# A change to a kernel

A Trainium2 kernel in Tile for eight cores. Each change is traced through the code before it is run; then its result is given, and at the end why.

## The reference

~~~python
import numpy as np
import jax
import jax.numpy as jnp
def _softmax(x, axis=-1):
    return jax.nn.softmax(x, axis=axis)
def _gelu(x):
    return jax.nn.gelu(x, approximate=True)
def _silu(x):
    return jax.nn.silu(x)
def _sigmoid(x):
    return jax.nn.sigmoid(x)
def _layernorm(x, axis=-1, eps=1e-05):
    m = jnp.mean(x, axis=axis, keepdims=True)
    v = jnp.var(x, axis=axis, keepdims=True)
    return (x - m) / jnp.sqrt(v + eps)
def _scatter_add(tgt, idx, src, axis=0):
    return tgt.at[idx].add(src)
def _segment_sum(src, seg, n):
    return jax.ops.segment_sum(src, seg, n)
kernel_name = 'mk_adj_ffn_d1_adj_r2_b4f3a0'
def setup_float32(seed: int=0):
    np.random.seed(seed)
    _w = jnp.asarray
    def _rec_inputs():
        import jax
        import jax.numpy as jnp
        _gk = jax.random.key(0)
        x = -0.0002928 + 1 * jax.random.normal(jax.random.fold_in(_gk, 1), (3327, 256), jnp.float32)
        _a = jax.random.bernoulli(jax.random.fold_in(_gk, 2), 0.00480914, (3327, 3327))
        _af = _a.astype(jnp.float32)
        adj = _af
        return (x, adj)
    x, adj = _rec_inputs()
    def _L0_gnn_setup():
        import jax, jax.numpy as jnp
        import numpy as np
        N = 4096
        D_IN = 256
        HEADS = 8
        DPH = 256 // HEADS
        EDGE_P = 0.01
        key = jax.random.key(0)
        k1, k2, k3 = jax.random.split(key, 3)
        H = jax.random.normal(k1, (N, D_IN), dtype=jnp.float32)
        adj = (jax.random.uniform(k2, (N, N)) < EDGE_P).astype(jnp.float32)
        limit = float(np.sqrt(6.0 / (D_IN + DPH)))
        W = jax.random.uniform(k3, (HEADS, D_IN, DPH), jnp.float32, -limit, limit)
        b = jnp.zeros((HEADS, DPH), jnp.float32)
        return {'H': H, 'adj': adj, 'W': W, 'b': b}
    _L0_gnn_all = _L0_gnn_setup()
    _L0_gnn_in = {k: v for k, v in _L0_gnn_all.items() if k in ('W', 'b')}
    del _L0_gnn_all
    def _L0_ffn_setup():
        import jax, jax.numpy as jnp
        import numpy as np
        B, S, D, H, E = (4, 512, 256, 1024, 8)
        key = jax.random.key(0)
        ks = jax.random.split(key, 7)
        scale = 1.0 / np.sqrt(D)
        return {'x': jax.random.normal(ks[0], (B, S, D), dtype=jnp.float32), 'Wg': jax.random.normal(ks[1], (D, E), dtype=jnp.float32) * scale, 'bg': jnp.zeros((E,), dtype=jnp.float32), 'W1': jax.random.normal(ks[2], (E, D, H), dtype=jnp.float32) * scale, 'b1': jnp.zeros((E, H), dtype=jnp.float32), 'W2': jax.random.normal(ks[3], (E, H, D), dtype=jnp.float32) * (1.0 / np.sqrt(H)), 'b2': jnp.zeros((E, D), dtype=jnp.float32)}
    _L0_ffn_all = _L0_ffn_setup()
    _L0_ffn_in = {k: v for k, v in _L0_ffn_all.items() if k in ('Wg', 'bg', 'W1', 'b1', 'W2', 'b2')}
    del _L0_ffn_all
    return {'x': x, 'adj': adj, 'L0_gnn_W': _L0_gnn_in['W'], 'L0_gnn_b': _L0_gnn_in['b'], 'L0_ffn_Wg': _L0_ffn_in['Wg'], 'L0_ffn_bg': _L0_ffn_in['bg'], 'L0_ffn_W1': _L0_ffn_in['W1'], 'L0_ffn_b1': _L0_ffn_in['b1'], 'L0_ffn_W2': _L0_ffn_in['W2'], 'L0_ffn_b2': _L0_ffn_in['b2']}
def reference_float32(x, adj, L0_gnn_W, L0_gnn_b, L0_ffn_Wg, L0_ffn_bg, L0_ffn_W1, L0_ffn_b1, L0_ffn_W2, L0_ffn_b2):
    import jax
    import jax.numpy as jnp
    def _L0_gnn_ref(H, adj, W, b):
        import jax, jax.numpy as jnp
        import numpy as np
        N = 4096
        D_IN = 256
        HEADS = 8
        DPH = 256 // HEADS
        EDGE_P = 0.01
        H_ = jnp.einsum('nd,hde->hne', H, W)
        out = jnp.einsum('nm,hme->hne', adj, H_) + b[:, None, :]
        return jnp.transpose(out, (1, 0, 2)).reshape(H.shape[0], HEADS * DPH)
    def _L0_ffn_ref(x, Wg, bg, W1, b1, W2, b2):
        import jax, jax.numpy as jnp
        import numpy as np
        B, S, D, H, E = (4, 512, 256, 1024, 8)
        b, s, d = x.shape
        xf = x.reshape(-1, d)
        logits = xf @ Wg + bg
        scores = jax.nn.softmax(logits, axis=-1)
        top_s, top_i = jax.lax.top_k(scores, 1)
        idx = top_i[:, 0]
        sc = top_s[:, 0]
        n_experts = Wg.shape[1]
        out = jnp.zeros_like(xf)
        for e in range(n_experts):
            h = jax.nn.relu(xf @ W1[e] + b1[e]) @ W2[e] + b2[e]
            out = jnp.where((idx == e)[:, None], h, out)
        out = out * sc[:, None]
        return out.reshape(b, s, d)
    x = x + _L0_gnn_ref(_layernorm(x, axis=-1), adj, L0_gnn_W, L0_gnn_b)
    x = x + _L0_ffn_ref(_layernorm(x, axis=-1)[None], L0_ffn_Wg, L0_ffn_bg, L0_ffn_W1, L0_ffn_b1, L0_ffn_W2, L0_ffn_b2)[0]
    return x
_drawn_inputs = setup_float32
def setup_float32(seed=0):
    import zlib
    import numpy as np
    out = dict(_drawn_inputs(seed))
    spreads = {'L0_gnn_b': (0.0, 0.403),
     'L0_ffn_bg': (0.0, 0.721),
     'L0_ffn_b1': (0.0, 0.8),
     'L0_ffn_b2': (0.0, 0.8)}
    factors = {}
    for name, (base, spread) in spreads.items():
        noise = np.random.default_rng([zlib.crc32(name.encode()), seed]).standard_normal(out[name].shape)
        drawn = base * np.exp(spread * noise) if base else spread * noise
        out[name] = jnp.asarray(drawn.astype(out[name].dtype))
    for name, factor in factors.items():
        out[name] = (out[name] * factor).astype(out[name].dtype)
    return out
def setup_inputs():
    return {k: jnp.asarray(v).astype(jnp.bfloat16) for k, v in setup_float32(0).items()}
def reference(**inputs):
    out = reference_float32(**{k: v.astype(jnp.float32) for k, v in inputs.items()})
    return jax.tree.map(lambda v: v.astype(jnp.bfloat16), out)
~~~

## The kernel

This version passes the check below. Lines that stand in the diff are not repeated here, as marked.

~~~python
import numpy as np
import ml_dtypes
import concourse.bass as bass
import concourse.tile as tile
from concourse import mybir
from concourse.libnrt import PhysicalAddress, get_dma_mask_from_physical, logical_to_physical_core_id
F32, BF16, F16, I32 = mybir.dt.float32, mybir.dt.bfloat16, mybir.dt.float16, mybir.dt.int32
ALU = mybir.AluOpType
ACTF = mybir.ActivationFunctionType
AX = mybir.AxisListType
ET = mybir.EngineType
N, D, E, H = 3327, 256, 8, 1024
TP, NT = 104, 4
R = TP * NT
NC = 26
GROUPS = [(0, 2)] + [(c, c + 4) for c in range(2, 26, 4)]
CAP = 64
NOV = 6
NB = E + NOV
# ... lines 20 to 25 stand in the diff
def input_shard_spec():
    return {}
def _consts():
    c = np.zeros((128, 128 + TP + 128 + 128 + 32), np.float32)
    c[:, :128] = np.eye(128)
    k, m = np.meshgrid(np.arange(TP), np.arange(TP), indexing="ij")
# ... lines 32 to 43 stand in the diff
    return c.astype(ml_dtypes.bfloat16), np.ascontiguousarray(f.astype(np.float32))
def kernel(tc, ins, outs):
    nc = tc.nc
    V, S, G, PE = nc.vector, nc.scalar, nc.gpsimd, nc.tensor
    out = outs[0]
    x, adj = ins["x"], ins["adj"]
    cb, cf = _consts()
    cb_d = nc.inline_tensor(cb, name="cb")
# ... lines 52 to 57 stand in the diff
        tc.sbuf_pool(name="work", bufs=3) as wp,
# ... lines 59 to 65 stand in the diff
        ones = cbf[:, 128 + TP:256 + TP]
        onesd = cbf[:, 256 + TP:384 + TP]
# ... lines 68 to 89 stand in the diff
        br = cp.tile([82, 128], BF16, name="br")
        wg = cp.tile([128, 2, E], BF16, name="wg")
        gb = cp.tile([1, 2, D], BF16, name="gb")
        bg = cp.tile([TP, E], BF16, name="bg")
        cfs = cp.tile([128, cf.shape[1]], F32, name="cfs")
        G.dma_start(br[0:64, :], ins["L0_ffn_b1"][:, :].rearrange("e (c p) -> (e c) p", p=128))
        G.dma_start(br[64:80, :], ins["L0_ffn_b2"][:, :].rearrange("e (c p) -> (e c) p", p=128))
        G.dma_start(br[80:82, :], ins["L0_gnn_b"][:, :].rearrange("h e -> (h e)").rearrange("(c p) -> c p", p=128))
        G.dma_start(wg[:], ins["L0_ffn_Wg"][:, :].rearrange("(k p) e -> p k e", p=128))
        G.dma_start(gb[:], ins["L0_gnn_b"][:, :].rearrange("h e -> (h e)").unsqueeze(0).unsqueeze(0)
# ... lines 100 to 127 stand in the diff
        thrs = cfs[:, 80:128].rearrange("p (e i) -> p e i", i=NOV)
        exs = cfs[:, 128:176].rearrange("p (j e) -> p j e", e=E)
        on8 = cfs[:, 176:184]
        k64 = cfs[0:TP, 184:192]
# ... lines 132 to 138 stand in the diff
        wov2 = bp.tile([128, 4, 8, D], BF16, name="wov2")
        xn = bp.tile([128, NC, D], BF16, name="xn")
        zt = bp.tile([128, 2, R], BF16, name="zt")
        epst = cp.tile([128, 1], F32, name="epst")
        G.memset(epst[:], EPS)
        warm = cp.tile([128, 512], BF16, name="warm")
        V.memset(warm[:], 0.0)
        zrow = warm[0:1, 0:32]
        x2 = [pp.tile([TP, 2, D], F32, name=f"x2{i}") for i in range(2)]
        def misc(shape, dtype, name):
            return pp.tile(shape, dtype, name=name, tag="misc")
        wps = misc([128, 512], F32, "wps")
        for _ in range(15):
            PE.matmul(wps[:], lhsT=warm[:, 0:128], rhs=warm[:], start=True, stop=True)
        def rstd_of(var, n, p, tag):
            r = wp.tile([p, n], F32, name="rstd", tag=tag)
# ... lines 155 to 161 stand in the diff
            st = wp.tile([128, n, 6], F32, name="st", tag="st")
            mv = wp.tile([128, n, 2], F32, name="mv", tag="mv")
            for i in range(n):
                V.bn_stats(st[:, i, :], xr[:, c0 + i, :])
            for i in range(n):
                V.bn_aggr(mv[:, i, :], st[:, i, :])
            return mv
        def scales(g, mv):
            n = GROUPS[g][1] - GROUPS[g][0]
            rstd = rstd_of(mv[:, :, 1], n, 128, "rstd")
            nmr = wp.tile([128, n], F32, name="nmr", tag="nmr")
            G.tensor_tensor(nmr[:], mv[:, :, 0], rstd[:], op=ALU.mult)
            G.tensor_scalar(nmr[:], nmr[:], -1.0, None, op0=ALU.mult)
            return mv, rstd, nmr
        def norm(g, sts):
            mv, rstd, nmr = sts
# ... lines 178 to 184 stand in the diff
                else:
# ... lines 186 to 192 stand in the diff
        xlt = bp.tile([128, 2, R], BF16, name="xlt")
        wgh = cp.tile([128, 2, 2, E], BF16, name="wgh")
        gh = cp.tile([128, 2, 2, E], BF16, name="gh")
        with (
            tc.psum_pool(name="ptr", bufs=2) as ptr,
            tc.psum_pool(name="pz", bufs=1) as pz,
        ):
            zps = [pz.tile([128, R], F32, name=f"zps{k}") for k in range(2)]
            def mac(c):
                for k in range(2):
                    PE.matmul(zps[k][:], lhsT=xn[:, c, k * 128:(k + 1) * 128], rhs=at[:, c, :],
                              start=(c == 0), stop=(c == NC - 1))
            def split(dst, src):
                V.tensor_copy(dst[:, 0, :, :], src)
                V.tensor_tensor(dst[:, 1, :, :], src, dst[:, 0, :, :], op=ALU.subtract)
            pr = {}
            def prep_a():
                pr["cm"] = misc([128, 128], BF16, "cmpb")
                PE.transpose(pr["cm"][:, 0:82], br[:], ident[0:82, 0:82])
                pr["wtp"] = ptr.tile([128, 2, D], BF16, name="wtp", tag="tr")
                for a in range(2):
                    for k in range(2):
                        PE.transpose(pr["wtp"][:, a, k * 128:(k + 1) * 128], gwf[k][:, a * 128:(a + 1) * 128], ident)
            def prep_b():
                pb = pr["cm"]
                V.tensor_scalar(nbc[:, :, 0:8], pb[:, 0:64].rearrange("p (e c) -> p e c", c=8),
                                -1.0, None, op0=ALU.mult)
                V.tensor_scalar(nbc[:, :, 8:10], pb[:, 64:80].rearrange("p (e c) -> p e c", c=2),
                                -1.0, None, op0=ALU.mult)
                V.tensor_copy(gbc[:], pb[:, 80:82])
                pr["wt"] = cp.tile([128, 2, D], BF16, name="wt")
                S.copy(pr["wt"][:], pr["wtp"][:])
            def prep_c():
                pr["cm"] = misc([128, E], F32, "cm")
                for k in range(2):
                    PE.matmul(pr["cm"][:], lhsT=onesd, rhs=wg[:, k, :], start=(k == 0), stop=(k == 1))
                pr["xl"] = ptr.tile([128, 2, R], BF16, name="xltp", tag="tr")
                for k in range(2):
                    for t in range(NT):
                        PE.transpose(pr["xl"][:, k, t * TP:(t + 1) * TP], xl[:, t, k * 128:(k + 1) * 128],
                                     ident[0:TP, 0:TP])
            def prep_d():
                wgc = cp.tile([128, 2, E], F32, name="wgc")
                V.tensor_tensor(wgc[:], wg[:], pr["cm"][:].unsqueeze(1).broadcast_to([128, 2, E]), op=ALU.subtract)
                split(wgh, wgc[:])
                for k in range(2):
                    S.activation(xlt[:, k, :], pr["xl"][:, k, :], ACTF.Identity, bias=gbc[:, k:k + 1])
            def prep_e():
                gp = misc([128, 2, E], F32, "gp")
                wt = pr["wt"]
                for k in range(2):
                    for a in range(2):
                        for h in range(2):
                            PE.matmul(gp[:, k, :], lhsT=wt[:, a, k * 128:(k + 1) * 128], rhs=wgh[:, h, a, :],
                                      start=(a == 0 and h == 0), stop=(a == 1 and h == 1))
                pr["gp"] = gp
            def prep_f():
                gs = cp.tile([128, 2, E], F32, name="gs")
                V.tensor_copy(gs[:], pr["gp"][:])
                split(gh, gs[:])
            def prep_x2():
                for i in range(2):
                    PE.matmul(x2[i][:].rearrange("p t d -> p (t d)"), lhsT=ones[0:1, 0:TP],
                              rhs=gb[:].rearrange("p t d -> p (t d)"), start=True, stop=False)
                    for u in range(2):
                        PE.matmul(x2[i][:, u, :], lhsT=ident[0:TP, 0:TP], rhs=xl[:, 2 * i + u, :],
                                  start=False, stop=False)
            def prep_lg():
                lg = misc([TP, NT, E], F32, "lg")
                PE.matmul(lg[:].rearrange("p t e -> p (t e)"), lhsT=ones[0:1, 0:TP], rhs=zrow,
                          start=True, stop=False)
                for t in range(NT):
                    for k in range(2):
                        for h in range(2):
                            PE.matmul(lg[:, t, :], lhsT=xlt[:, k, t * TP:(t + 1) * TP], rhs=wgh[:, h, k, :],
                                      start=False, stop=False)
# ... lines 269 to 274 stand in the diff
                if g >= 1:
# ... lines 276 to 301 stand in the diff
        PT = bp.tile([128, NQ, R], BF16, name="PT")
        slB = bp.tile([128, R], F16, name="slB")
        xs = bp.tile([128, NQ, 2, 128], BF16, name="xs")
        yb = bp.tile([128, NQ, D], BF16, name="yb")
        with (
            tc.psum_pool(name="ph", bufs=2) as ph,
            tc.psum_pool(name="p1", bufs=1) as p1,
        ):
            st2 = cp.tile([TP, NT, 6], F32, name="st2")
            mv2 = cp.tile([TP, NT, 2], F32, name="mv2")
            for t in range(NT):
                for k in range(2):
                    PE.matmul(x2[t // 2][:, t % 2, :], lhsT=zt[:, k, t * TP:(t + 1) * TP], rhs=gwf[k],
                              start=False, stop=(t % 2 == 1 and k == 1))
            for t in range(NT):
                for k in range(2):
                    for h in range(2):
                        PE.matmul(lg[:, t, :], lhsT=zt[:, k, t * TP:(t + 1) * TP], rhs=gh[:, h, k, :],
                                  start=False, stop=(t == NT - 1 and k == 1 and h == 1))
            def dummies(n):
# ... lines 322 to 328 stand in the diff
                V.bn_aggr(mv2[:, t, :], st2[:, t, :])
            rstd2 = rstd_of(mv2[:, :, 1], NT, TP, "rstd2")
            l = cp.tile([TP, NT, E], F32, name="l")
            V.tensor_tensor(l[:], lg[:], rstd2[:].unsqueeze(2).broadcast_to([TP, NT, E]), op=ALU.mult)
            nmr2 = cp.tile([TP, NT], F32, name="nmr2")
            V.tensor_tensor(l[:], l[:], bg[:].unsqueeze(1).broadcast_to([TP, NT, E]), op=ALU.add)
            V.scalar_tensor_tensor(nmr2[:], mv2[:, :, 0], -1.0, rstd2[:], op0=ALU.mult, op1=ALU.mult)
            mx = cp.tile([TP, NT], F32, name="mx")
            V.tensor_reduce(mx[:], l[:], axis=AX.X, op=ALU.max)
            def xn2_of(t):
                S.activation(xn2[:, t, :], x2[t // 2][:, t % 2, :], ACTF.Identity,
                             bias=nmr2[:, t:t + 1], scale=rstd2[:, t:t + 1])
            xn2_of(0)
            xn2_of(1)
            def bct(a, p=TP):
                return a.unsqueeze(2).broadcast_to([p, NT, E])
            oh = cp.tile([TP, NT, E], F32, name="oh")
            ohb = cp.tile([TP, NT, E], BF16, name="ohb")
            fi = cp.tile([TP, NT], F32, name="fi")
            V.tensor_tensor(oh[:], l[:], bct(mx[:]), op=ALU.is_equal)
            V.tensor_tensor(oh[:], oh[:], w8v, op=ALU.mult)
            V.tensor_reduce(fi[:], oh[:], axis=AX.X, op=ALU.max)
            V.tensor_tensor(ohb[:], w8v, bct(fi[:]), op=ALU.is_equal)
            cnt = misc([128, 2, 32], F32, "cnt")
            rk = cnt[0:TP, 0, :].rearrange("p (t e) -> p t e", e=E)
            PE.matmul(cnt[0:TP, 0, :], lhsT=ones[0:1, 0:TP], rhs=e64row, start=True, stop=False)
            PE.matmul(cnt[0:TP, 0, :], lhsT=tri, rhs=ohb[:].rearrange("p t e -> p (t e)"), start=False, stop=False)
            for t in range(NT - 1):
                PE.matmul(rk[:, t + 1:, :], lhsT=ones[0:TP, 0:TP],
                          rhs=ohb[:, t:t + 1, :].broadcast_to([TP, NT - 1 - t, E]),
# ... lines 359 to 367 stand in the diff
            xn2_of(2)
            xn2_of(3)
            se = cp.tile([TP, NT], F32, name="se")
            sc16 = cp.tile([TP, NT], F16, name="sc16")
            scs = cp.tile([128, NQ], F32, name="scs")
            rs = cp.tile([TP, NT, E], F32, name="rs")
            rr = cp.tile([TP, NT], F32, name="rr")
            V.tensor_tensor(rs[:], rk, ohb[:], op=ALU.mult)
            V.tensor_reduce(rr[:], rs[:], axis=AX.X, op=ALU.add)
# ... lines 377 to 390 stand in the diff
            kx = cp.tile([128, E], F32, name="kx")
            kb = cp.tile([TP, E], F32, name="kb")
            shi = cp.tile([TP, NT], F32, name="shi")
            sl16 = cp.tile([TP, NT], F16, name="sl16")
            a0 = cp.tile([128, NOV, E], F32, name="a0")
            a1 = cp.tile([128, NOV, E], F32, name="a1")
            bov = cp.tile([128, NOV, 10], F32, name="bov")
            bpr = cp.tile([128, NOV, 10, E], F32, name="bpr")
            exf = cp.tile([1, NOV], F32, name="exf")
            exi = cp.tile([1, NOV + 1], I32, name="exi")
            def bj(a):
                return a.unsqueeze(1).broadcast_to([128, NOV, E])
            def last_tables():
# ... lines 404 to 410 stand in the diff
                V.scalar_tensor_tensor(kb[:], kx[0:TP, :], float(CAP), k64, op0=ALU.mult, op1=ALU.subtract)
                V.tensor_copy(exi[:, NOV:NOV + 1], ki[0:1, E - 1:E])
                yield V.tensor_tensor(a0[:], a0[:], a1[:], op=ALU.subtract)
                V.tensor_tensor(rs[:], ohb[:], kb[:].unsqueeze(1).broadcast_to([TP, NT, E]), op=ALU.mult)
                G.tensor_tensor(bpr[:], a0[:].unsqueeze(2).broadcast_to([128, NOV, 10, E]),
                                nbc[:].rearrange("p e c -> p c e").unsqueeze(1).broadcast_to([128, NOV, 10, E]),
                                op=ALU.mult)
                yield V.tensor_tensor(a1[0:1], a0[0:1], exs[0:1], op=ALU.mult)
                V.tensor_reduce(shi[:], rs[:], axis=AX.X, op=ALU.add)
                yield V.tensor_reduce(exf[:], a1[0:1], axis=AX.X, op=ALU.add)
                V.tensor_tensor(shi[:], shi[:], rr[:], op=ALU.add)
                yield V.tensor_copy(exi[:, 0:NOV], exf[:])
                V.scalar_tensor_tensor(shi[:], um[:], -FAR, shi[:], op0=ALU.mult, op1=ALU.add)
# ... lines 424 to 430 stand in the diff
            def broadcast_slots():
                sp = misc([128, R], F32, "sp")
                for t in range(NT):
                    PE.matmul(sp[:, t * TP:(t + 1) * TP], lhsT=sl16[:, t:t + 1].broadcast_to([TP, 128]),
                              rhs=ident16[:], start=True, stop=True)
                S.copy(slB[:], sp[:])
            def unsort_table(q):
                V.tensor_scalar(PT[:, q, :], slB[:], iop[:, q:q + 1], None, op0=ALU.is_equal)
            def sort(q):
                xp = p1.tile([128, 2 * 128 + 1], F32, name="xp", tag="xp")
                for k in range(2):
                    for t in range(NT):
                        PE.matmul(xp[:, k * 128:(k + 1) * 128], lhsT=xn2[:, t, k * 128:(k + 1) * 128],
                                  rhs=P[:, t, q * 128:(q + 1) * 128], start=(t == 0), stop=(t == NT - 1))
# ... lines 445 to 459 stand in the diff
                (V if j % 2 == 0 else G).tensor_copy(
                    wov2[:, j % 4, :, :], w2[:, bass.ds(exv[j], 1)].rearrange("p o c d -> p (o c) d"))
            def weights(b):
                if b < E:
                    return w1[:, b], w2[:, b], nbc[:, b, :]
                return wov1[:, (b - E) % 4], wov2[:, (b - E) % 4], bov[:, b - E, :]
            def ffn1(b):
                w1e, _, nb = weights(b)
                q, i = divmod(b, 2)
                hp = ph.tile([128, 8, CAP], F32, name="hp", tag="hp")
                ht = wp.tile([128, 8, CAP + 1], BF16, name="ht", tag="ht")
                hts[b] = ht
                for c in range(8):
                    for k in range(2):
                        PE.matmul(hp[:, c, :], lhsT=w1e[:, k, c * 128:(c + 1) * 128],
                                  rhs=xs[:, q, k, i * CAP:(i + 1) * CAP], start=(k == 0), stop=(k == 1))
# ... lines 476 to 482 stand in the diff
                yp = (misc([128, 2, CAP + 1], F32, "yp1") if i else
                      p1.tile([128, 2, CAP + 1], F32, name="yp", tag="yp"))
                for d in range(2):
                    for c in range(8):
# ... lines 487 to 504 stand in the diff
                              start=False, stop=(q >= NQ - 2 and t % 2 == 1), skip_group_check=True)
            NB0, NQ0 = NB - 2, NQ - 1
            LAG = 7
# ... lines 508 to 524 stand in the diff
                    stage2(1)
                    stage2(0)
                if E <= b <= E + 1:
                    stage1(b - E + 2)
                    stage2(b - E + 2)
# ... lines 530 to 542 stand in the diff
                    stage2(j)
                unsort_table(NQ - 1)
                sort(NQ - 1)
                for b in (NB - 2, NB - 1):
                    ffn1(b)
                for b in (NB - 2, NB - 1):
# ... lines 549 to 554 stand in the diff
        every = bp.tile([TP, 8, NT * D], BF16, name="every")
        def store(r, src):
            nc.sync.dma_start(out[row_start(r):row_start(r) + R, :].rearrange("(t p) d -> p t d", t=NT),
                              src.rearrange("p (t d) -> p t d", t=NT))
        with tc.collective(replica_groups=[list(range(8))], shared_outs=[every[:]], sems=8) as cc:
            for arm in tc.SwitchCoreId([ET.Pool, ET.SP], n=256):
                rank = arm.logical % 8
                phys = [logical_to_physical_core_id(arm.logical - rank + r, arm.node_id_4) for r in range(8)]
                masks = [get_dma_mask_from_physical(phys[r], phys[0]) for r in range(8)]
                if rank == 0:
                    store(0, fin[:])
                    cc.wait_entry_barrier(synchronizes=[every[:]])
                    for r in range(1, 8):
                        cc.wait_inc(cc.sems[r], masks[r].bit_count(), acquire=[every[:, r, :]])
                        store(r, every[:, r, :])
                else:
                    to = PhysicalAddress.from_phys(phys[0], node_id=arm.node_id_4)
                    cc.remote_dma(every[:, rank, :], fin[:], remote_sem=cc.sems[rank], pid=to.pnc,
                                  routing_id=to.rid, dma_engine_mask=masks[rank])
~~~

## The check

Each version is built for the chip and then run in the instruction-level simulator with its race detector on. The run must end, and the outputs must be finite and agree with the reference within bounds. A version can fail by a data race, a semaphore race, a deadlock, NaN or inf, wrong values, a read of memory that it has not written, or a refusal by the build. The simulator fills memory that was never written with NaN and refuses most reads of bytes that still belong to an earlier tile. Tile gives a tile its slot at its first write; tiles of one tag take their slots in the order in which the code first writes them, while other ready work may be reordered; a deadlock over slots is found when the kernel is built.

## Change 1, to the kernel above

~~~diff
--- before.py
+++ after.py
@@ -20,6 +20,7 @@
 NQ = NB // 2
 SLOTS = NB * CAP
 FAR = 4096.0
+CODE = 512
 EPS = 1e-5
 def row_start(r):
     return r * (N - R) // 7
@@ -32,12 +33,12 @@
     c[:TP, 128:128 + TP] = (k < m)
     c[:, 128 + TP:256 + TP] = 1.0
     c[:, 256 + TP:384 + TP] = 1.0 / D
-    c[:, 384 + TP:] = np.tile(CAP * np.arange(E), NT)
+    c[:, 384 + TP:] = np.tile(CODE * np.arange(E) - 2048, NT)
     w8 = np.tile(8.0 - np.arange(E), NT)
     jr = np.repeat(np.arange(NOV), E)
     thr = np.tile(np.arange(1, NOV + 1) * CAP, E)
     ex = np.tile(np.arange(E), NOV)
-    k64 = CAP * np.arange(E) - (FAR + CAP * (E - 1))
+    k64 = CODE * np.arange(E) - 2048 - (FAR + CAP * (E - 1))
     f = np.concatenate([w8, jr, thr, ex, np.ones(E), k64])
     f = np.broadcast_to(f, (128, f.size))
     f = np.concatenate([f, np.arange(128)[:, None] + 128 * np.arange(NQ)[None, :]], axis=1)
@@ -52,6 +53,7 @@
     cf_d = nc.inline_tensor(cf, name="cf")
     pid = nc.sync.partition_id()
     start = nc.sync.snap((pid * (N - R)) // 7, min_val=0, max_val=N - R)
+    s_start = S.snap((S.partition_id() * (N - R)) // 7, min_val=0, max_val=N - R)
     with (
         tc.sbuf_pool(name="const", bufs=1) as cp,
         tc.sbuf_pool(name="big", bufs=1) as bp,
@@ -59,7 +61,6 @@
         tc.psum_pool(name="pp", bufs=1) as pp,
         tc.manual_schedule(),
     ):
-        S.preload_act_table_set("natural_log_exp_and_others")
         cbf = cp.tile([128, cb.shape[1]], BF16, name="cbf")
         ident = cbf[:, 0:128]
         tri = cbf[0:TP, 128:128 + TP]
@@ -68,22 +69,14 @@
         e64row = cbf[0:1, 384 + TP:416 + TP]
         xr = bp.tile([128, NC, D], BF16, name="xr")
         at = bp.tile([128, NC, R], BF16, name="at")
-        def load_x(g):
-            c0, c1 = GROUPS[g]
-            lo, hi = c0 * 128, min(c1 * 128, N)
-            full = (hi - lo) // 128
-            nc.sync.dma_start(xr[:, c0:c0 + full, :],
-                              x[lo:lo + full * 128, :].rearrange("(c p) d -> p c d", p=128))
-            if lo + full * 128 < hi:
-                nc.sync.dma_start(xr[:, c1 - 1, :], x[N - 128:N, :])
-        def load_adj(g):
-            c0, c1 = GROUPS[g]
-            lo, hi = c0 * 128, min(c1 * 128, N)
-            if hi - lo < (c1 - c0) * 128:
-                nc.sync.dma_start_transpose(at[:, c0:c1 - 1, :], adj[bass.ds(start, R), lo:lo + (c1 - 1 - c0) * 128])
-                nc.sync.dma_start_transpose(at[:, c1 - 1:c1, :], adj[bass.ds(start, R), N - 128:N])
-            else:
-                nc.sync.dma_start_transpose(at[:, c0:c1, :], adj[bass.ds(start, R), lo:hi])
+        def chunk_row(c):
+            return max(0, 128 * c - 1)
+        def load_x(c0, c1):
+            lo = chunk_row(c0)
+            S.dma_start(xr[:, c0:c1, :], x[lo:lo + (c1 - c0) * 128, :].rearrange("(c p) d -> p c d", p=128))
+        def load_adj(c0, c1):
+            lo = chunk_row(c0)
+            nc.sync.dma_start_transpose(at[:, c0:c1, :], adj[bass.ds(start, R), lo:lo + (c1 - c0) * 128])
         xl = bp.tile([TP, NT, D], BF16, name="xl")
         gw = cp.tile([128, 2, 8, 32], BF16, name="gw")
         gwf = [gw[:, k, :, :].rearrange("p h e -> p (h e)") for k in range(2)]
@@ -100,28 +93,34 @@
                     .broadcast_to([1, 2, D]))
         G.dma_start(bg[:], ins["L0_ffn_bg"][:].unsqueeze(0).broadcast_to([TP, E]))
         def load_gw(k):
-            nc.sync.dma_start(gw[:, k, :, :],
-                              ins["L0_gnn_W"][:, k * 128:(k + 1) * 128, :].rearrange("h p e -> p h e"))
-        load_x(0)
-        load_x(1)
-        load_x(2)
-        load_adj(0)
-        nc.sync.dma_start(cbf[:], cb_d[:, :])
-        load_x(3)
-        load_adj(1)
-        load_x(4)
-        load_adj(2)
-        load_x(5)
-        load_gw(0)
-        load_adj(3)
-        load_x(6)
-        load_gw(1)
-        load_adj(4)
-        nc.sync.dma_start(xl[:], x[bass.ds(start, R), :].rearrange("(t p) d -> p t d", t=NT))
-        load_adj(5)
-        nc.sync.dma_start(cfs[:], cf_d[:, :])
-        load_adj(6)
-        iota = cp.tile([128, SLOTS], F16, name="iota")
+            S.dma_start(gw[:, k, :, :], ins["L0_gnn_W"][:, k * 128:(k + 1) * 128, :].rearrange("h p e -> p h e"))
+        load_x(0, 1)
+        load_x(1, 2)
+        load_x(*GROUPS[1])
+        load_x(*GROUPS[2])
+        load_adj(0, 1)
+        load_adj(1, 2)
+        load_x(*GROUPS[3])
+        S.dma_start(cbf[:], cb_d[:, :])
+        load_adj(*GROUPS[1])
+        S.preload_act_table_set("natural_log_exp_and_others")
+        def load_0():
+            load_x(*GROUPS[4])
+            load_adj(*GROUPS[2])
+        def load_1():
+            load_x(*GROUPS[5])
+            load_gw(0)
+            load_adj(*GROUPS[3])
+        def load_2():
+            load_x(*GROUPS[6])
+            load_gw(1)
+            load_adj(*GROUPS[4])
+        def load_3():
+            S.dma_start(xl[:], x[bass.ds(s_start, R), :].rearrange("(t p) d -> p t d", t=NT))
+            load_adj(*GROUPS[5])
+            load_adj(*GROUPS[6])
+        codes = cp.tile([128, E * CAP], F16, name="codes")
+        iota = cp.tile([128, NOV * CAP], F16, name="iota")
         ident16 = cp.tile([TP, TP], F16, name="ident16")
         w8v = cfs[0:TP, 0:32].rearrange("p (t e) -> p t e", e=E)
         jrs = cfs[:, 32:80].rearrange("p (j e) -> p j e", e=E)
@@ -132,7 +131,7 @@
         iop = cfs[:, 192:192 + NQ]
         w1 = bp.tile([128, E, 2, H], BF16, name="w1")
         w2 = bp.tile([128, E, 8, D], BF16, name="w2")
-        for e in range(E):
+        def load_w(e):
             nc.sync.dma_start(w1[:, e, :, :], ins["L0_ffn_W1"][e].rearrange("(k p) h -> p k h", p=128))
             nc.sync.dma_start(w2[:, e, :, :], ins["L0_ffn_W2"][e].rearrange("(c p) d -> p c d", p=128))
         wov1 = bp.tile([128, 4, 2, H], BF16, name="wov1")
@@ -155,7 +154,7 @@
             S.activation(r[:], var, ACTF.Ln, bias=epst[0:p, :])
             S.activation(r[:], r[:], ACTF.Exp, scale=-0.5)
             return r
-        NE = "AAGAAVGAAAGAA"
+        NE = ["AV"] + ["AAGV"] * 6
         def stats(g):
             c0, c1 = GROUPS[g]
             n = c1 - c0
@@ -178,7 +177,7 @@
             c0, c1 = GROUPS[g]
             for c in range(c0, c1):
                 i = c - c0
-                m = NE[c % 13]
+                m = NE[g][i]
                 if m == "A":
                     S.activation(xn[:, c, :], xr[:, c, :], ACTF.Identity,
                                  bias=nmr[:, i:i + 1], scale=rstd[:, i:i + 1])
@@ -186,7 +185,7 @@
                     (V if m == "V" else G).tensor_scalar(
                         xn[:, c, :], xr[:, c, :], mv[:, i, 0:1], rstd[:, i:i + 1],
                         op0=ALU.subtract, op1=ALU.mult)
-                if c == NC - 1:
+                if c == 1:
                     V.memset(xn[0:1, c, :], 0.0)
         nbc = cp.tile([128, E, 10], F32, name="nbc")
         gbc = cp.tile([128, 2], F32, name="gbc")
@@ -269,6 +268,7 @@
                 return lg
             sts = {}
             NG = len(GROUPS)
+            loads = [load_0, load_1, load_2, load_3]
             for g in range(NG + 1):
                 if g < NG:
                     mv = stats(g)
@@ -276,26 +276,37 @@
                     norm(g - 1, sts.pop(g - 1))
                 if g < NG:
                     sts[g] = scales(g, mv)
+                if g < 4:
+                    loads[g]()
+                if g == 3:
+                    for e in range(E):
+                        load_w(e)
+                        if e == 0:
+                            nc.sync.dma_start(cfs[:], cf_d[:, :])
+                if g == 4:
+                    prep_b()
                 if g == 5:
-                    prep_b()
+                    prep_d()
                 if g == 6:
-                    prep_d()
-                if g == 7:
                     prep_f()
+                if g == NG:
+                    lg = prep_lg()
                 if g >= 1:
                     for c in range(*GROUPS[g - 1]):
                         mac(c)
+                if g == 3:
+                    prep_a()
                 if g == 4:
-                    prep_a()
-                if g == 5:
                     prep_c()
                     prep_x2()
-                if g == 6:
+                if g == 5:
                     prep_e()
-            lg = prep_lg()
-            V.tensor_copy(zt[:, 0, :], zps[0][:])
-            S.copy(zt[:, 1, :], zps[1][:])
-        G.iota(iota[:], [[1, SLOTS]], base=0, channel_multiplier=0, allow_small_or_imprecise_dtypes=True)
+            HR = R // 2
+            for h in range(2):
+                V.tensor_copy(zt[:, 0, h * HR:(h + 1) * HR], zps[0][:, h * HR:(h + 1) * HR])
+                S.copy(zt[:, 1, h * HR:(h + 1) * HR], zps[1][:, h * HR:(h + 1) * HR])
+        G.iota(codes[:], [[CODE, E], [1, CAP]], base=-2048, channel_multiplier=0, allow_small_or_imprecise_dtypes=True)
+        G.iota(iota[:], [[1, NOV * CAP]], base=E * CAP, channel_multiplier=0, allow_small_or_imprecise_dtypes=True)
         G.tensor_copy(ident16[:], ident[0:TP, 0:TP])
         xn2 = bp.tile([TP, NT, D], BF16, name="xn2")
         P = bp.tile([TP, NT, SLOTS], BF16, name="P")
@@ -322,7 +333,7 @@
                 d = ph.tile([128, 512], F32, name="dmy", tag="hp")
                 for _ in range(n):
                     PE.matmul(d[:], lhsT=warm[:, 0:128], rhs=warm[:], start=True, stop=True)
-            dummies(12)
+            dummies(11)
             for t in range(NT):
                 V.bn_stats(st2[:, t, :], x2[t // 2][:, t % 2, :])
             for t in range(NT):
@@ -359,9 +370,11 @@
                           start=False, stop=(t == NT - 2))
             for t in range(NT):
                 PE.matmul(cnt[:, 1, 0:E], lhsT=ones[0:TP, :], rhs=ohb[:, t, :], start=(t == 0), stop=(t == NT - 1))
-            dummies(6)
+            dummies(5)
             lim = cp.tile([TP, NT], F32, name="lim")
-            V.tensor_scalar(lim[:], fi[:], -float(CAP), float(CAP * (E + 1)), op0=ALU.mult, op1=ALU.add)
+            V.tensor_scalar(lim[:], fi[:], -float(CODE), float(CODE * E - 2048 + CAP), op0=ALU.mult, op1=ALU.add)
+            lo0 = cp.tile([TP, NT], F32, name="lo0")
+            V.tensor_scalar(lo0[:], fi[:], float(CODE - CAP), 2048.0 - (CODE - CAP) * E, op0=ALU.mult, op1=ALU.add)
             dl = cp.tile([TP, NT, E], F32, name="dl")
             V.tensor_tensor(dl[:], l[:], bct(mx[:]), op=ALU.subtract)
             S.activation(dl[:], dl[:], ACTF.Exp)
@@ -377,14 +390,12 @@
             V.tensor_reduce(se[:], dl[:], axis=AX.X, op=ALU.add)
             um = cp.tile([TP, NT], F32, name="um")
             slo = cp.tile([TP, NT], F32, name="slo")
-            V.tensor_tensor(um[:], rr[:], lim[:], op=ALU.is_ge)
-            V.scalar_tensor_tensor(slo[:], um[:], FAR, rr[:], op0=ALU.mult, op1=ALU.add)
             with nc.allow_low_precision(reason="score in fp16"):
                 V.reciprocal(sc16[:], se[:])
             M = E * CAP
             for lo, hi in ((0, 128), (128, M)):
                 for t in range(NT):
-                    V.tensor_scalar(P[:, t, lo:hi], iota[0:TP, lo:hi], slo[:, t:t + 1], None, op0=ALU.is_equal)
+                    V.tensor_scalar(P[:, t, lo:hi], codes[0:TP, lo:hi], rr[:, t:t + 1], None, op0=ALU.is_equal)
             ge = cp.tile([128, E, NOV], F32, name="ge")
             ke = cp.tile([128, E], F32, name="ke")
             ki = cp.tile([128, E], F32, name="ki")
@@ -404,7 +415,10 @@
                 yield V.tensor_tensor(ge[:], cnt[:, 1, 0:E].unsqueeze(2).broadcast_to([128, E, NOV]), thrs,
                                       op=ALU.is_gt)
                 yield V.tensor_reduce(ke[:], ge[:], axis=AX.X, op=ALU.add)
+                V.tensor_tensor(um[:], rr[:], lim[:], op=ALU.is_ge)
+                V.tensor_tensor(slo[:], rr[:], lo0[:], op=ALU.add)
                 yield V.tensor_tensor_scan(ki[:], on8, ke[:], 0.0, op0=ALU.mult, op1=ALU.add)
+                V.scalar_tensor_tensor(slo[:], um[:], FAR, slo[:], op0=ALU.mult, op1=ALU.add)
                 yield V.tensor_tensor(kx[:], ki[:], ke[:], op=ALU.subtract)
                 V.tensor_tensor(a1[:], jrs, bj(ki[:]), op=ALU.is_ge)
                 yield V.tensor_tensor(a0[:], jrs, bj(kx[:]), op=ALU.is_ge)
@@ -424,7 +438,7 @@
                 yield V.tensor_tensor(sl16[:], slo[:], shi[:], op=ALU.min)
                 broadcast_slots()
                 for t in range(NT):
-                    yield V.tensor_scalar(P[:, t, M:], iota[0:TP, M:], shi[:, t:t + 1], None, op0=ALU.is_equal)
+                    yield V.tensor_scalar(P[:, t, M:], iota[0:TP, :], shi[:, t:t + 1], None, op0=ALU.is_equal)
                 yield V.tensor_reduce(bov[:], bpr[:], axis=AX.X, op=ALU.add)
                 for q in range(NQ - 1):
                     yield unsort_table(q)
@@ -445,15 +459,14 @@
                 for t in range(NT):
                     PE.matmul(xp[:, 256:257], lhsT=P[:, t, q * 128:(q + 1) * 128], rhs=sc16[:, t:t + 1],
                               start=(t == 0), stop=(t == NT - 1))
-                S.copy(xs[:, q, :, :].rearrange("p k s -> p (k s)"), xp[:, 0:256])
+                if q == 0:
+                    for k in range(2):
+                        S.copy(xs[:, q, k, :], xp[:, k * 128:(k + 1) * 128])
+                else:
+                    S.copy(xs[:, q, :, :].rearrange("p k s -> p (k s)"), xp[:, 0:256])
                 S.copy(scs[:, q:q + 1], xp[:, 256:257])
             hts, yss = {}, {}
             exv = []
-            def overflow_registers():
-                _, v = nc.values_load_multi_w_load_instructions(
-                    exi[0:1, 0:NOV], engines=(ET.DVE, ET.Pool), min_val=0, max_val=E - 1,
-                    skip_runtime_bounds_check_because="a sum over the experts of one-hot row times expert number")
-                exv.extend(v)
             def stage1(j):
                 V.tensor_copy(wov1[:, j % 4, :, :], w1[:, bass.ds(exv[j], 1)].rearrange("p o k h -> p (o k) h"))
             def stage2(j):
@@ -476,7 +489,7 @@
                 G.tensor_scalar(ht[:, :, CAP], nb[:, 0:8], -1.0, None, op0=ALU.mult)
                 V.tensor_tensor(ht[:, :, 0:CAP], hp[:], nb[:, 0:8].unsqueeze(2).broadcast_to([128, 8, CAP]),
                                 op=ALU.max)
-            def ffn2(b):
+            def ffn2(b, quick=False):
                 _, w2e, nb = weights(b)
                 q, i = divmod(b, 2)
                 ht = hts.pop(b)
@@ -487,18 +500,27 @@
                         PE.matmul(yp[:, d, :], lhsT=w2e[:, c, d * 128:(d + 1) * 128], rhs=ht[:, c, :],
                                   start=(c == 0), stop=(c == 7))
                 c1 = wp.tile([128, 2], F32, name="c1", tag="c1")
-                V.tensor_tensor(c1[:], yp[:, :, CAP], nb[:, 8:10], op=ALU.subtract)
                 if i == 0:
                     yss[q] = wp.tile([128, 2, 128], BF16, name="ysq", tag="ysq")
+                if quick:
+                    for d in range(2):
+                        V.tensor_scalar(yss[q][:, d, i * CAP:(i + 1) * CAP], yp[:, d, 0:CAP], yp[:, d, CAP:CAP + 1],
+                                        nb[:, 8 + d:9 + d], op0=ALU.add, op1=ALU.subtract)
+                    return
+                V.tensor_tensor(c1[:], yp[:, :, CAP], nb[:, 8:10], op=ALU.subtract)
                 for d in range(2):
                     S.activation(yss[q][:, d, i * CAP:(i + 1) * CAP], yp[:, d, 0:CAP], ACTF.Identity,
                                  bias=c1[:, d:d + 1])
-            def back(q):
+            def back(q, quick=False):
                 ysq = yss.pop(q)
                 yt = p1.tile([128, D], BF16, name="yt", tag="yt")
                 for d in range(2):
                     PE.transpose(yt[:, d * 128:(d + 1) * 128], ysq[:, d, :], ident)
-                S.activation(yb[:, q, :], yt[:], ACTF.Copy, scale=scs[:, q:q + 1])
+                if quick:
+                    S.activation(yb[:, q, 0:128], yt[:, 0:128], ACTF.Copy, scale=scs[:, q:q + 1])
+                    V.tensor_scalar(yb[:, q, 128:256], yt[:, 128:256], scs[:, q:q + 1], None, op0=ALU.mult)
+                else:
+                    S.activation(yb[:, q, :], yt[:], ACTF.Copy, scale=scs[:, q:q + 1])
             def unsort(q):
                 for t in range(NT):
                     PE.matmul(x2[t // 2][:, t % 2, :], lhsT=PT[:, q, t * TP:(t + 1) * TP], rhs=yb[:, q, :],
@@ -508,17 +530,23 @@
             FILL = [1, 3, 3, 3, 4, 3, 5] + [1] * 8
             sort(0)
             fill = last_tables()
-            for b in range(NB0 + 1):
-                if b < NB0:
-                    ffn1(b)
-                    if b % 2 == 0 and b // 2 + 1 < NQ0:
-                        sort(b // 2 + 1)
+            def registers():
+                _, v = nc.values_load_multi_w_load_instructions(
+                    exi[0:1, 0:NOV], engines=(ET.DVE, ET.Pool), min_val=0, max_val=E - 1,
+                    skip_runtime_bounds_check_because="a sum over the experts of one-hot row times expert number")
+                exv.extend(v)
+                return nc.values_load(exi[0:1, NOV:NOV + 1], engines=(ET.PE, ET.DVE, ET.Activation, ET.Pool),
+                                      min_val=0, max_val=NOV)
+            for b in range(NB0):
+                ffn1(b)
+                if b % 2 == 0 and b // 2 + 1 < NQ0:
+                    sort(b // 2 + 1)
                 if b >= 1:
                     ffn2(b - 1)
                 for _ in range(FILL[b]):
                     next(fill, None)
                 if b == 5:
-                    overflow_registers()
+                    nov = registers()
                 if b == E - 1:
                     stage1(0)
                     stage1(1)
@@ -530,13 +558,11 @@
                 if b >= 3 and b % 2 == 1:
                     back((b - 3) // 2)
                 if b >= LAG:
-                    unsort(b - LAG) if b - LAG < NQ0 - 1 else None
+                    unsort(b - LAG)
             for _ in fill:
                 pass
-            back(NQ0 - 1)
-            unsort(NQ0 - 1)
-            nov = nc.values_load(exi[0:1, NOV:NOV + 1], engines=(ET.PE, ET.DVE, ET.Activation, ET.Pool),
-                                 min_val=0, max_val=NOV)
+            ffn2(NB0 - 1, quick=True)
+            unsort(NQ0 - 2)
             with tc.If(nov > NOV - 2):
                 for j in (NOV - 2, NOV - 1):
                     stage1(j)
@@ -549,6 +575,8 @@
                     ffn2(b)
                 back(NQ - 1)
                 unsort(NQ - 1)
+            back(NQ0 - 1, quick=True)
+            unsort(NQ0 - 1)
             fin = bp.tile([TP, NT * D], BF16, name="fin")
             S.copy(fin[:, 0:2 * D], x2[0][:].rearrange("p t d -> p (t d)"))
             V.tensor_copy(fin[:, 2 * D:], x2[1][:].rearrange("p t d -> p (t d)"))
~~~

### Trace

**1. The hunks in order.**
- Constants: `CODE = 512`; the `e64row` constants in `cb` and `k64` in `cf` change coding.
- `s_start`, an ACT register.
- The table preload moves behind DMA issues; `load_x` moves to the ACT queue; chunks are re-cut by `chunk_row`; `xr` and `at` loads are spread over the loop.
- `codes` and `iota` replace the one `iota`; `load_w`, `cfs`, `gw` and `xl` loads move.
- `NE` is indexed by group; the zeroed row moves to chunk 1.
- Preps move one group earlier; `prep_lg` precedes the last macs; `zt` is copied in halves.
- `dummies` counts shrink.
- `lim` changes, `lo0` is new; `um` and `slo` move into `last_tables`.
- `P` compares against `codes` and `rr`; `sort(0)` copies in two.
- `quick` forms of `ffn2` and `back` (tags `yp`, misc, `yt`, `ysq`).
- `registers()` at b = 5 also loads `nov`; the block loop loses its last trip; the tail is rewritten (`x2` banks).

**2. Chunk rows.** N = 3327 = 26·128 − 1. `chunk_row` gives 0, 127, 255, ..., 3199, and 3199 + 128 = 3327. Group (2,6) covers 255 to 766 and chunk 6 begins at 767. Only row 127 occurs twice, at chunk 0 partition 127 and chunk 1 partition 0. `if c == 1: V.memset(xn[0:1, c, :], 0.0)` removes exactly that copy. The transposed `at` slices start at multiples of 832 bytes, a multiple of 32, and R = 416 is a multiple of 16, as the Trainium skill's DMA page asks. All transposes stay on SP, so there is one transposing stream.

**3. Is anything read before its load is issued?** Before the loop: x groups 0 to 3, adj 0 and 1, `cbf`. Trip g = 0 loads x4 and adj2; g = 1 x5, gw0, adj3; g = 2 x6, gw1, adj4; g = 3 `xl`, adj5, adj6, weights, `cfs`. `stats(4)` at g = 4 has x4, `stats(6)` has x6. Macs at g use group g − 1: g = 3 uses adj2, g = 7 uses adj6. `prep_a` (g = 3) needs both `gw` halves, issued by g = 2. `prep_c` and `prep_x2` (g = 4) need `xl`, issued at g = 3. `cfs` is first read after the loop. Closed.

**4. Do the preps still follow their producers, and does tag `misc` rotate?** cmpb: written g3, read by `prep_b` g4. cm: written g4, read by `prep_d` g5. gp: written g5 by `prep_e`, after `prep_d` made `wgh`; read g6 by `prep_f`. lg: written g7, after gp's read. One slot suffices. Tag `tr` holds wtp, then xltp, in its two slots. PSUM is 3 + 2 + 2 = 7 banks here and 3 + 2 + 3 = 8 later.

**5. Does the new coding survive bf16 and fp16?** `CODE * e - 2048` runs from −2048 to 1536 in steps of 512, exact in bf16. The rank is at most 415 < 512, so codes of two experts cannot meet. `codes` runs from −2048 to 1599, exact in fp16, and covers ranks 0 to 63 only; a higher rank matches nothing.
With `fi` = 8 − e, `lim` = 512e − 2048 + 64 and `lo0` = 2048 − 448e. Then `slo` = 64e + rank, as required. `kb + rr` = 64·kx + rank + 4096 + 448; with `um` = 1 the FAR term leaves 512 + 64·kx + (rank − 64), the overflow slot. With `um` = 0 the value exceeds 4096 and `min` takes `slo`.
`iota` now starts at 512 and has 384 columns, the width of `P[:, t, M:]` (896 − 512). Arithmetic closed.

**6. Are `um`, `slo`, `exi` written before their readers?** `um` and `slo` are written after yield 2; `um`'s other reader and `sl16` come later in the same generator. Yields: ge, ke, ki, kx, a0, a0−a1, a1, exf, exi (9), sl16 (10), four P columns (14), bov (15), six unsort tables (21). `FILL` through b = 5 sums to 17, so both `exi` writes precede `registers()`. By b = 6 it is 22, so every table `PT[:, 0..5]` exists before the first `unsort` at b = 7.

**7. `quick` operands.** `V.tensor_scalar` in `ffn2` has one PSUM tensor input and two fp32 `[P, 1]` scalars; by the Trainium skill's PSUM page pointer scalars do not count against the one-PSUM-input rule. b = 11 has i = 1, so `yss[5]` exists from b = 10. `c1` gets no write on that path and hence no slot. `back` lets ACT and DVE read different halves of `yt` in one bank; automatic dependency tracking serialises a same-bank pair within a tensor. Two engine reads, no hazard left.

**8. The block loop by hand.** NB = 14, NQ = 7, so NB0 = 12 and NQ0 = 6; LAG = 7.
Before: `range(NB0 + 1)` gives b = 0..12 with `unsort(b - LAG) if b - LAG < NQ0 - 1 else None`. b = 7, 8, 9, 10, 11 give q = 0, 1, 2, 3, 4. b = 12 gives 5, refused because 5 < 5 is false; `unsort(NQ0 - 1)` = `unsort(5)` follows the loop. Each q is added once.
After: `range(NB0)` gives b = 0..11.
- b = 7: `unsort(b - LAG)` = `unsort(0)`.
- b = 9: `unsort(2)`, after `back(3)`.
- b = 11: `ffn2(10)`, `back(4)`, `unsort(4)`.

After the loop: `ffn2(11, quick=True)`, then `unsort(NQ0 - 2)` = `unsort(4)`. Then the conditional, `back(5)`, `unsort(5)`.

**9. Does q = 4 really enter twice?** The removed trip b = 12 did no `unsort`, so the added line does not stand in for a lost one. `unsort` issues `PE.matmul(x2[t // 2][:, t % 2, :], lhsT=PT[:, q, ...], rhs=yb[:, q, :], start=False, ...)`. By the PSUM page a matmul without the first flag adds where the written bit is set, and `prep_x2` set it over all of `x2`. `yb[:, 4, :]` and `PT[:, 4, :]` are untouched between the calls. The same product is therefore added twice, by `unsort(4)` at b = 11 and by `unsort(4)` after the loop.

**10. Which rows does this hit?** q = 4 is blocks b = 8 and 9, slots 512 to 639: the first two overflow blocks. They hold tokens with rank ≥ 64 in their expert. A core has 416 rows over 8 experts, an average of 52 against CAP = 64, and the reference draws `L0_ffn_bg` with spread 0.721, which skews routing. Were no expert to exceed 64, `PT[:, 4, :]` would be zero and the repeat harmless; with such bias that is very unlikely on eight cores. Affected rows come out as x plus twice the scaled FFN output, a finite error of the size of the FFN term itself.

**11. Remaining places.** Moving `back(5)`/`unsort(5)` behind the conditional keeps `yss[5]` alive next to `yss[6]`; tag `ysq` has three slots. `skip_group_check=True` covers the changed stop order, and stop has no effect on the data. `s_start` equals `start`, taken on the ACT side for the ACT-issued `xl` load.

**12. Weighing.** Loads, preps, coding and quick operands close. The repeated `unsort(4)` is in the issue order itself, so it occurs on every schedule, and nothing found stops the build or run before it. The forecast is finite wrong values in the rows of the first two overflow blocks.

Verdict before the run: it gives wrong values (chance of passing: 3 in 100).

### Result

The version gave wrong values.

~~~text
AssertionError: relative error 4.221158e-02 > 2e-2
assert 0.04221158122459628 < 0.02
~~~

## Trying a fix

Steps 8 and 9 found this fault: the message's relative error of 4.221158e-02 against 2e-2 is the finite error that `unsort(4)`, issued at b = 11 and again as `unsort(NQ0 - 2)`, leaves. A repair must issue each q once; dropping the tail call matches the unconditional `unsort(b - LAG)`.

~~~diff
--- before.py
+++ after.py
@@ -563,5 +563,4 @@
                 pass
             ffn2(NB0 - 1, quick=True)
-            unsort(NQ0 - 2)
             with tc.If(nov > NOV - 2):
                 for j in (NOV - 2, NOV - 1):
~~~

The loop now adds q = 0 to 4 once each, the conditional adds q = 6, and the tail adds q = 5. `back(4)` still precedes `unsort(4)` at b = 11. The patch adds no tile or instruction, so slots and banks stay as in the run that reached the comparison. A smaller numerical fault could have been hidden, but the slot codes, the chunk rows and the quick biases all recompute correctly, so a pass is expected. Chance of passing: 94 in 100.

The patched version passed the check.

The pass confirms that one `unsort(4)` is enough and that no second fault trips the check; the patched version was not run on a chip. It cures the fault and adds no order. It gives up the tail placement: `unsort(4)` now follows `back(4)` with no `ffn2(11, quick=True)` between them. A guard in the loop that stops at q = 3 would keep the tail call. No run tested the other hunks alone.

## Why change 1 failed

By the Trainium skill's PSUM page a matmul without the first flag adds wherever the written bit is set, so each q may reach `x2` only once. Before the change, q = 4 came only from b = 11: the guard `b - LAG < NQ0 - 1` refused q = 5 at b = 12, and the call after the loop was `unsort(NQ0 - 1)`. By the same page a chip would add twice too, without an error (not run).

The trace in hindsight. The forecast of finite wrong values was right. Steps 8 and 9 decided it and hold. Recounted, the numbers of steps 5 and 6 hold as well: 17 `next` calls on the generator before `registers()`, 22 by b = 6 against its 21 yields, and codes from −2048 to 1599.

Step 10 rested in part on a guess, that some expert exceeds 64 rows on a core. The runs bear it out: the patch only drops the second call, so had `PT[:, 4, :]` been zero on every core, the outputs could not have changed from failing to passing. The patched version keeps the recoding and the quick paths, closed in steps 5 and 7; its pass supports those steps without proving each of them.

To carry over. When a software-pipelined loop loses its last trip and its tail is rewritten, list every index that the accumulating call receives in loop and tail, before and after; each must occur as often as the sum needs it, here once (q = 6 only inside the conditional), because in this kernel, whose `unsort` passes `skip_group_check=True`, neither a repeated nor a missing accumulating matmul raises an error.
